# A change to a kernel

A Trainium2 kernel in Tile for eight cores. Each change is traced through the code before it is run; then its result is given, and at the end why.

## The inputs

From the reference program:

~~~python
kernel_name = 'mk_recurrent_d1_jaxref_r8_fd75f4'
~~~

The reference program's inputs, by name, type and shape, before any split over the cores:

~~~text
L0_attn_hidden: bfloat16 [2, 1024, 128]
L0_attn_norm1_w: bfloat16 [128]
L0_attn_norm2_w: bfloat16 [128]
L0_attn_g_wq: bfloat16 [128, 128]
L0_attn_g_kv_down: bfloat16 [128, 32]
L0_attn_g_k_up: bfloat16 [32, 32]
L0_attn_g_v_up: bfloat16 [32, 32]
L0_attn_g_wo: bfloat16 [128, 128]
L0_attn_l_wq: bfloat16 [128, 128]
L0_attn_l_wk: bfloat16 [128, 32]
L0_attn_l_wv: bfloat16 [128, 32]
L0_attn_l_wo: bfloat16 [128, 128]
L0_ffn_router_weight: bfloat16 [8, 128]
L0_ffn_router_bias: bfloat16 [8]
L0_ffn_gate_up_proj: bfloat16 [8, 512, 128]
L0_ffn_gate_up_proj_bias: bfloat16 [8, 512]
L0_ffn_down_proj: bfloat16 [8, 128, 256]
L0_ffn_down_proj_bias: bfloat16 [8, 128]
~~~

## The kernel

This version passes the check below.

~~~python
import numpy as np
import ml_dtypes
import concourse.bass as bass
from concourse import mybir
F32 = mybir.dt.float32
I32 = mybir.dt.int32
BF = mybir.dt.bfloat16
AF = mybir.ActivationFunctionType
ALU = mybir.AluOpType
AX = mybir.AxisListType
CORES = ("core_a", "core_b", "hbm")
G4 = ("core_b", "hbm")
GROUPS = [list(range(8))]
def input_shard_spec():
    return {
        "L0_attn_hidden": ("core_a", None, None),
        "L0_attn_g_wq": (None, G4),
        "L0_attn_g_k_up": (None, G4),
        "L0_attn_g_v_up": (None, G4),
        "L0_ffn_gate_up_proj": (CORES, None, None),
        "L0_ffn_gate_up_proj_bias": (CORES, None),
        "L0_ffn_down_proj": (CORES, None, None),
    }
def _rope_table(pos, base):
    inv = 1.0 / base ** (np.arange(0, 8, 2, dtype=np.float32) / np.float32(8))
    ang = pos[:, None].astype(np.float32) * inv[None, :].astype(np.float32)
    c, s = np.cos(ang), np.sin(ang)
    C = np.repeat(c, 2, axis=1)
    S = np.stack([-s, s], axis=-1).reshape(len(pos), 8)
    return np.stack([C, S], axis=1).astype(np.float32)
def _tables():
    g = _rope_table(np.arange(1024), 1000000.0).reshape(8, 128, 2, 8).transpose(1, 0, 2, 3)
    l = _rope_table(np.arange(288), 10000.0).reshape(3, 96, 2, 8).transpose(1, 0, 2, 3)
    cons = np.zeros((128, 176), np.float32)
    cons[:, :128] = g.reshape(128, 128)
    cons[:96, 128:] = l.reshape(96, 48)
    per = np.zeros((8, 128, 336), ml_dtypes.bfloat16)
    flags = np.zeros((8, 128, 8), np.float32)
    for c in range(8):
        b, j = divmod(c, 4)
        flags[c, :, 4 * b:4 * b + 4] = 1.0
        for kt, (q0, w) in enumerate(QW):
            kk = 96 * kt + np.arange(96)[:, None]
            qq = q0 + np.arange(w)[None, :]
            d = qq - kk
            m = (d >= 0) & (d < 32)
            if j == 0:
                m &= kk >= 32
            per[c, :96, QOFF[kt]:QOFF[kt] + w] = m
    per[:, :, 320:336] = flags.view(ml_dtypes.bfloat16)
    return cons, per
QW = ((32, 96), (96, 128), (192, 96))
QOFF = (0, 96, 224)
SCALE = float(1 / np.sqrt(8))
PMAX = float(7.0 * (1.0 + np.tanh(0.851 * 7.0)))
LATE = 5
BOUND_G = 16.0
BOUND_L = 16.0
def kernel(tc, ins, outs):
    nc = tc.nc
    cons_np, per_np = _tables()
    dr = dict(cons=nc.inline_tensor(cons_np, name="ropec"), per=nc.inline_tensor(per_np, name="percore"))
    with tc.sbuf_pool(name="sb", bufs=1) as sb, tc.sbuf_pool(name="wk", bufs=2) as wk, \
            tc.psum_pool(name="ps", bufs=1) as ps:
        aw = sb.tile([128, 8, 768], BF, name="aw")
        got = sb.tile([32, 8, 288], BF, name="got")
        ao = sb.tile([128, 8, 256], BF, name="ao")
        with tc.manual_schedule():
            with tc.collective(replica_groups=GROUPS, shared_outs=[aw[:], got[:], ao[0:64], ao[64:128]], sems=4) as cc:
                _body(tc, nc, ins, outs[0], dr, sb, wk, ps, cc, aw, got, ao)
def _body(tc, nc, ins, out, dr, sb, wk, ps, cc, aw, got, ao):
    V, A, T, P = nc.vector, nc.scalar, nc.tensor, nc.gpsimd
    x = ins["L0_attn_hidden"][0]
    r_w, r_a, *r_o = cc.sems
    def S_(dt=F32, n=1024):
        return ps.tile([128, n], dt, name="s", tag="s", bufs=2)
    def F_(dt=F32, n=512):
        return ps.tile([128, n], dt, name="f", tag="f", bufs=3)
    def tl(shape, dt, name):
        return sb.tile(shape, dt, name=name)
    def fill(eng, ap, val):
        two = np.array([val, val], ml_dtypes.bfloat16).view(np.float32)[0]
        eng.memset(ap.bitcast(F32), float(two))
    xa = tl([128, 8, 128], BF, "xa")
    xr = x.rearrange("(t p) d -> p t d", p=128)
    n1 = tl([128, 1], BF, "n1")
    wg = tl([128, 64], BF, "wg")
    kvu = tl([32, 16], BF, "kvu")
    cons = tl([128, 176], F32, "cons")
    nc.sync.dma_start(out=xa[:, 0:4], in_=xr[:, 0:4])
    nc.scalar.dma_start(out=n1[:], in_=ins["L0_attn_norm1_w"][:].unsqueeze(1))
    nc.sync.dma_start(out=wg[:, 32:64], in_=ins["L0_attn_g_kv_down"][:, :])
    nc.scalar.dma_start(out=wg[:, 0:32], in_=ins["L0_attn_g_wq"][:, :])
    nc.sync.dma_start(out=kvu[:, 0:8], in_=ins["L0_attn_g_k_up"][:, :])
    nc.scalar.dma_start(out=kvu[:, 8:16], in_=ins["L0_attn_g_v_up"][:, :])
    nc.sync.dma_start(out=xa[:, 4:8], in_=xr[:, 4:8])
    nc.sync.dma_start(out=cons[:], in_=dr["cons"][:, :])
    tabg = cons[:, 0:128].rearrange("p (t c d) -> p t c d", t=8, c=2)
    tabl = cons[0:96, 128:176].rearrange("p (t c d) -> p t c d", t=3, c=2)
    we = tl([128, 4, 128], BF, "we")
    wd = tl([128, 256], BF, "wd")
    gub = tl([128, 4], BF, "gub")
    nc.sync.dma_start(out=we[:], in_=ins["L0_ffn_gate_up_proj"][0].rearrange("(c p) d -> p c d", p=128))
    nc.sync.dma_start(out=gub[:], in_=ins["L0_ffn_gate_up_proj_bias"][0].rearrange("(c p) -> p c", p=128))
    nc.sync.dma_start(out=wd[:], in_=ins["L0_ffn_down_proj"][0])
    pid = nc.sync.partition_id()
    j = pid % 4
    xf = tl([128, 2, 128], BF, "xf")
    nc.sync.dma_start(out=xf[:], in_=x[bass.ds(j * 256, 256), :].rearrange("(p t) d -> p t d", t=2))
    xh = tl([32, 128], BF, "xh")
    nc.sync.dma_start(out=xh[:], in_=x[bass.ds((j * 256 + 992) % 1024, 32), :])
    rw = tl([8, 128], BF, "rw")
    nc.sync.dma_start(out=rw[:], in_=ins["L0_ffn_router_weight"][:, :])
    rb = tl([1, 8], BF, "rb")
    nc.sync.dma_start(out=rb[:], in_=ins["L0_ffn_router_bias"][:].unsqueeze(0))
    db = tl([8, 128], BF, "db")
    nc.sync.dma_start(out=db[:], in_=ins["L0_ffn_down_proj_bias"][:, :])
    per = tl([128, 336], BF, "per")
    nc.sync.dma_start(out=per[:], in_=dr["per"][bass.ds(pid, 1)].rearrange("o p f -> p (o f)"))
    flg = per[0:32, 320:336].bitcast(F32)
    wo4 = tl([32, 4, 128], BF, "wo4")
    nc.sync.dma_start(out=wo4[:], in_=ins["L0_attn_g_wo"].rearrange("(g p) d -> p g d", p=32))
    n2 = tl([128, 1], BF, "n2")
    nc.sync.dma_start(out=n2[:], in_=ins["L0_attn_norm2_w"][:].unsqueeze(1))
    wl = tl([128, 192], BF, "wl")
    nc.sync.dma_start(out=wl[:, 0:128], in_=ins["L0_attn_l_wq"][:, :])
    nc.sync.dma_start(out=wl[:, 128:160], in_=ins["L0_attn_l_wk"][:, :])
    nc.sync.dma_start(out=wl[:, 160:192], in_=ins["L0_attn_l_wv"][:, :])
    wo2 = tl([128, 128], BF, "wo2")
    nc.sync.dma_start(out=wo2[:], in_=ins["L0_attn_l_wo"][:, :])
    onec = tl([128, 1], BF, "onec")
    V.memset(onec[:], 1.0)
    scr = tl([128, 2], F32, "scr")
    A.activation(scr[:, 0:1], onec[:], AF.Sqrt)
    wm = tl([128, 512], BF, "wm")
    fill(V, wm[:], 0.0)
    eye = tl([128, 128], BF, "eye")
    fill(P, eye[:], 0.0)
    P.affine_select(out=eye[:], in_=eye[:], compare_op=ALU.not_equal, fill=1.0, base=0,
                    pattern=[[-1, 128]], channel_multiplier=1)
    cen = tl([128, 128], BF, "cen")
    V.tensor_scalar(cen[:], eye[:], -1.0 / 128, None, op0=ALU.add)
    zq = tl([128, 8, 4, 32], BF, "zq")
    zk = tl([128, 8, 4, 32], BF, "zk")
    va = tl([128, 8, 16], BF, "va")
    fill(V, zq[:].rearrange("p t h d -> p (t h d)"), 0.0)
    fill(V, zk[:].rearrange("p t h d -> p (t h d)"), 0.0)
    fill(P, va[:].rearrange("p t d -> p (t d)"), 1.0)
    cm = tl([128, 128], BF, "cm")
    fill(P, cm[:], 0.0)
    P.affine_select(out=cm[:], in_=cm[:], compare_op=ALU.is_ge, fill=-30000.0, base=0,
                    pattern=[[1, 128]], channel_multiplier=-1)
    kz = tl([128, 4, 1024], BF, "kz")
    eyef = tl([128, 128], F32, "eyef")
    P.tensor_copy(eyef[:], eye[:])
    one = tl([1, 128], BF, "one")
    P.memset(one[:], 1.0)
    mine = tl([32, 8, 288], BF, "mine")
    P.memset(mine[:, :, 0:32], 0.0)
    w2 = tl([128, 352], BF, "w2")
    n2f = tl([128, 1], F32, "n2f")
    wo8 = tl([32, 8, 128], BF, "wo8")
    zl = tl([96, 3, 4, 4, 32], BF, "zl")
    zlk = tl([96, 3, 4, 32], BF, "zlk")
    vl = tl([96, 3, 4, 160], BF, "vl")
    ol = tl([96, 160], BF, "ol")
    vl40 = vl[:].rearrange("p t g (i s) -> p t g i s", s=40)
    ol40 = ol[:].rearrange("p (i s) -> p i s", s=40)
    fill(P, zl[:].rearrange("p t i g d -> p (t i g d)"), 0.0)
    fill(P, zlk[:].rearrange("p t g d -> p (t g d)"), 0.0)
    fill(P, ol[:], 0.0)
    P.memset(ol40[:, :, 0:8], 1.0)
    fill(P, vl[:].rearrange("p t g c -> p (t g c)"), 0.0)
    acc = ps.tile([128, 512], F32, name="acc")
    def warm(n, w=512):
        for _ in range(n):
            T.matmul(acc[:, 0:w], lhsT=wm[:, 0:128], rhs=wm[:, 0:w], start=True, stop=True)
    def newton(y, u, p, n):
        it = wk.tile([128, 64], I32, name="rs_i")[0:p, 0:n]
        t1 = wk.tile([128, 64], F32, name="rs_t")[0:p, 0:n]
        V.tensor_single_scalar(it, u.bitcast(I32), 1, op=ALU.arith_shift_right)
        yield
        V.tensor_scalar(it, it, -1.0, float(0x5F3759DF), op0=ALU.mult, op1=ALU.add)
        yield
        y0 = it.bitcast(F32)
        for k in range(2):
            V.tensor_tensor(t1, y0, y0, op=ALU.mult)
            yield
            V.scalar_tensor_tensor(t1, t1, -0.5, u, op0=ALU.mult, op1=ALU.mult)
            yield
            V.scalar_tensor_tensor(y, t1, 1.5, y0, op0=ALU.add, op1=ALU.mult)
            yield
            y0 = y
    warm(4)
    mn = tl([128, 128], BF, "mn")
    V.tensor_scalar(mn[:], cen[:], n1[:], None, op0=ALU.mult)
    pw = F_()
    T.matmul(pw[0:32, 64:192], lhsT=wg[:, 32:64], rhs=mn[:], start=True, stop=True)
    T.matmul(pw[:, 0:32], lhsT=mn[:], rhs=wg[:, 0:32], start=True, stop=True)
    kdT = tl([32, 128], BF, "kdT")
    A.copy(kdT[:], pw[0:32, 64:192])
    w1 = tl([128, 88], BF, "w1")
    xT = tl([128, 1024], BF, "xT")
    qT = tl([128, 1024], BF, "qT")
    kT = tl([128, 1024], BF, "kT")
    st = tl([128, 11, 6], F32, "st")
    mv = tl([128, 11, 2], F32, "mv")
    uu = tl([128, 8, 6], F32, "uu")
    t5 = tl([128, 8], F32, "t5")
    rr = tl([128, 8, 6], F32, "rr")
    uo = tl([128, 3], F32, "uo")
    ro = tl([128, 3], F32, "ro")
    nm = tl([128, 3], F32, "nm")
    P.memset(uo[:], 1.0)
    sq = tl([128, 8, 40], F32, "sq")
    ra = tl([128, 8, 40], F32, "ra")
    rb_ = tl([128, 8, 40], F32, "rb_")
    ms = tl([128, 8, 5], F32, "ms")
    H = (slice(0, 4), slice(4, 8))
    qk4 = lambda ap: ap.rearrange("p t (h d) -> p t h d", d=8)
    tb = lambda hf, c: tabg[:, H[hf], c].unsqueeze(2).to_broadcast([128, 4, 5, 8])
    def xt_front(hf):
        p = F_(BF, 1024)
        for t in range(4):
            T.transpose(p[:, t * 128:(t + 1) * 128], xa[:, 4 * hf + t], eye[:])
        return p
    def stats(hf):
        for t in range(4 * hf, 4 * hf + 4):
            V.bn_stats(st[:, t], xa[:, t])
        for t in range(4 * hf, 4 * hf + 4):
            V.bn_aggr(mv[:, t], st[:, t])
    ppv = [S_()[:, 0:512].rearrange("p (t c) -> p t c", t=4) for _ in range(2)]
    def proj(hf):
        for t in range(4):
            T.matmul(ppv[hf][:, t, 0:88], lhsT=xT[:, (4 * hf + t) * 128:(4 * hf + t + 1) * 128], rhs=w1[:],
                     start=True, stop=True)
        A.activation(sq[:, H[hf]], ppv[hf][:, :, 0:40], AF.Square)
    p0 = xt_front(0)
    A.copy(xT[:, 0:512], p0[:, 0:512])
    stats(0)
    T.matmul(pw[:, 32:48], lhsT=kdT[:], rhs=kvu[:], start=True, stop=True)
    sw_in = pw[:, 0:40].rearrange("p (c two) -> p c two", two=2)
    sw_out = w1[:, 40:80].rearrange("p (c two) -> p c two", two=2)
    V.tensor_copy(sw_out[:, :, 0], sw_in[:, :, 1])
    V.tensor_copy(sw_out[:, :, 1], sw_in[:, :, 0])
    V.tensor_copy(w1[:, 0:40], pw[:, 0:40])
    V.tensor_copy(w1[:, 80:88], pw[:, 40:48])
    proj(0)
    p1 = xt_front(1)
    A.copy(xT[:, 512:1024], p1[:, 0:512])
    stats(1)
    proj(1)
    wc = tl([128, 4, 128], BF, "wc")
    P.tensor_tensor(wc[:], we[:], we[:, :, 0:1].to_broadcast([128, 4, 128]), op=ALU.subtract)
    P.tensor_copy(wc[:, 0:2, 0:1], gub[:, 0:2].unsqueeze(2))
    P.tensor_scalar(wc[:, 2:4, 0:1], gub[:, 2:4].unsqueeze(2), 1.0, None, op0=ALU.add)
    fill(P, kz[:].rearrange("p h n -> p (h n)"), 0.0)
    mw = tl([128, 768], BF, "mw")
    pe = F_(BF, 1024)
    for c in range(2):
        T.transpose(pe[:, 512 + c * 128:512 + (c + 1) * 128], wd[:, c * 128:(c + 1) * 128], eye[:])
    for c in range(4):
        T.transpose(pe[:, c * 128:(c + 1) * 128], wc[:, c], eye[:])
    V.tensor_reduce(ms[:, H[0]], qk4(sq[:, H[0]]), axis=AX.X, op=ALU.add)
    V.tensor_tensor(qk4(ra[:, H[0]]), qk4(ppv[0][:, :, 0:40]), tb(0, 0), op=ALU.mult)
    V.tensor_scalar(uu[:, :, 5], mv[:, 0:8, 1], 1.0 + 1e-6, 1e-11, op0=ALU.mult, op1=ALU.add)
    V.tensor_reduce(ms[:, H[1]], qk4(sq[:, H[1]]), axis=AX.X, op=ALU.add)
    V.tensor_scalar(t5[:], uu[:, :, 5], 1e-6, None, op0=ALU.mult)
    V.tensor_tensor(qk4(rb_[:, H[0]]), qk4(ppv[0][:, :, 40:80]), tb(0, 1), op=ALU.mult)
    V.scalar_tensor_tensor(uu[:, :, 0:5], ms[:], 0.125, t5[:].unsqueeze(2).to_broadcast([128, 8, 5]),
                           op0=ALU.mult, op1=ALU.add)
    P.tensor_tensor(ra[:, H[0]], ra[:, H[0]], rb_[:, H[0]], op=ALU.add)
    A.activation(rr[:], uu[:], AF.Sqrt)
    A.activation(scr[:, 1:2], onec[:], AF.Exp)
    A.copy(mw[:], pe[:, 0:768])
    inc_w = cc.remote_dma_broadcast_einops(aw[:], mw[:], remote_sem=r_w, repeat="R p f -> S p R f")
    V.tensor_tensor(qk4(ra[:, H[1]]), qk4(ppv[1][:, :, 0:40]), tb(1, 0), op=ALU.mult)
    rf = rr[:].rearrange("p t c -> p (t c)")
    V.reciprocal(rf, rf)
    okg = tl([128, 8, 5], F32, "okg")
    okb = tl([128, 40], BF, "okb")
    flagi = tl([1, 2], I32, "flagi")
    P.tensor_tensor(okg[:], rr[:, :, 0:5], rr[:, :, 0:5], op=ALU.mult)
    P.tensor_tensor(okg[:], okg[:], ms[:], op=ALU.mult)
    def norm_k(hf):
        V.tensor_tensor(zk[:, H[hf], :, 0:8], ra[:, H[hf], 32:40].unsqueeze(2).to_broadcast([128, 4, 4, 8]),
                        rr[:, H[hf], 4:5].unsqueeze(3).to_broadcast([128, 4, 4, 8]), op=ALU.mult)
    def norm_q(hf, eng=V):
        eng.tensor_tensor(zq[:, H[hf], :, 0:8], qk4(ra[:, H[hf]])[:, :, 0:4],
                          rr[:, H[hf], 0:4].unsqueeze(3).to_broadcast([128, 4, 4, 8]), op=ALU.mult)
    def norm_v(hf):
        V.tensor_tensor(va[:, H[hf], 0:8], ppv[hf][:, :, 80:88],
                        rr[:, H[hf], 5:6].to_broadcast([128, 4, 8]), op=ALU.mult)
    def turn(hf, z):
        pk = F_(BF, 1024)
        for t in range(4):
            T.transpose(pk[:, t * 128:(t + 1) * 128], z[:, 4 * hf + t].rearrange("p h d -> p (h d)"), eye[:])
        return pk
    norm_k(0)
    pk = turn(0, zk)
    norm_q(0)
    pq = turn(0, zq)
    A.copy(kT[:, 0:512], pk[:, 0:512])
    norm_v(0)
    for t in range(2):
        V.bn_stats(st[:, 8 + t], xf[:, t])
    V.bn_stats(st[0:32, 10], xh[:])
    V.tensor_copy(qT[:, 0:512], pq[:, 0:512])
    V.tensor_tensor(qk4(rb_[:, H[1]]), qk4(ppv[1][:, :, 40:80]), tb(1, 1), op=ALU.mult)
    norm_v(1)
    V.tensor_tensor(ra[:, H[1]], ra[:, H[1]], rb_[:, H[1]], op=ALU.add)
    norm_k(1)
    norm_q(1)
    xn = tl([128, 3, 128], F32, "xn")
    for t in range(2):
        V.bn_aggr(mv[:, 8 + t], st[:, 8 + t])
    V.bn_aggr(mv[0:32, 10], st[0:32, 10])
    V.tensor_scalar(uo[:, 0:2], mv[:, 8:10, 1], 1e-5, None, op0=ALU.add)
    V.tensor_scalar(uo[0:32, 2:3], mv[0:32, 10:11, 1], 1e-5, None, op0=ALU.add)
    for _ in newton(ro[:], uo[:], 128, 3):
        pass
    for t in range(2):
        V.tensor_scalar(xn[:, t], xf[:, t], mv[:, 8 + t, 0:1], ro[:, t:t + 1],
                        op0=ALU.subtract, op1=ALU.mult)
    V.tensor_scalar(xn[0:32, 2], xh[:], mv[0:32, 10, 0:1], ro[0:32, 2:3], op0=ALU.subtract, op1=ALU.mult)
    def prep1():
        pk, pq = turn(1, zk), turn(1, zq)
        yield
        V.tensor_copy(kT[:, 512:1024], pk[:, 0:512])
        V.tensor_copy(qT[:, 512:1024], pq[:, 0:512])
        for h in range(4):
            nc.sync.dma_start(out=kz[32 * h:32 * h + 32, h], in_=kT[32 * h:32 * h + 32, :])
        yield
    xnT = tl([128, 288], BF, "xnT")
    xnF = tl([128, 256], BF, "xnF")
    xnTf = tl([128, 288], F32, "xnTf")
    rwT = tl([128, 8], F32, "rwT")
    top = tl([128, 2, 8], F32, "top")
    cw = tl([128, 2, 8], F32, "cw")
    ew = tl([128, 2, 8], F32, "ew")
    nmx = tl([128, 2], F32, "nmx")
    ssum = tl([128, 2], F32, "ssum")
    cwh = tl([128, 2, 8], F32, "cwh")
    cwb = tl([128, 2, 8], BF, "cwb")
    cT = tl([8, 256], BF, "cT")
    y = tl([128, 2, 128], F32, "y")
    hT = tl([128, 8, 2, 256], BF, "hT")
    gg = tl([128, 2, 128], F32, "gg")
    def own():
        prw = F_(BF, 1024)
        T.transpose(prw[:, 0:8], rw[:], eye[0:8, 0:8])
        pxn = F_()
        T.transpose(pxn[:, 0:32], xn[0:32, 2], eyef[0:32, 0:32])
        for t in range(2):
            T.transpose(pxn[:, 32 + t * 128:160 + t * 128], xn[:, t], eyef[:])
        yield
        V.tensor_copy(rwT[:], prw[:, 0:8])
        V.tensor_copy(xnTf[:], pxn[:, 0:288])
        V.tensor_copy(xnF[:], xnTf[:, 32:288])
        P.memset(xnF[0:1, :], 1.0)
        P.tensor_copy(xnT[:, 0:32], xnTf[:, 0:32])
        P.tensor_copy(xnT[:, 32:288].rearrange("d (p t) -> d t p", t=2),
                      xnTf[:, 32:288].rearrange("d (t p) -> d t p", t=2))
        yield
        plg = F_()
        for t in range(2):
            T.matmul(plg[:, t * 8:t * 8 + 8], lhsT=xnTf[:, 32 + t * 128:160 + t * 128], rhs=rwT[:],
                     start=True, stop=False)
            T.matmul(plg[:, t * 8:t * 8 + 8], lhsT=one[0:1, :], rhs=rb[:], start=False, stop=True)
        for t in range(2):
            V.max(top[:, t], plg[:, t * 8:t * 8 + 8])
        V.tensor_single_scalar(okb[:], okg[:].rearrange("p t c -> p (t c)"), BOUND_G, op=ALU.is_le)
        P.tensor_scalar(nmx[:], top[:, :, 0], -1.0, None, op0=ALU.mult)
        yield
        for t in range(2):
            A.activation(ew[:, t], plg[:, t * 8:t * 8 + 8], AF.Exp, bias=nmx[:, t:t + 1])
        yield
        for t in range(2):
            V.scalar_tensor_tensor(cw[:, t], plg[:, t * 8:t * 8 + 8], top[:, t, 3:4], ew[:, t],
                                   op0=ALU.is_ge, op1=ALU.mult)
        V.tensor_reduce(ssum[:], cw[:], axis=AX.X, op=ALU.add)
        V.reciprocal(ssum[:], ssum[:])
        V.tensor_tensor(cwb[:], cw[:], ssum[:].unsqueeze(2).to_broadcast([128, 2, 8]), op=ALU.mult)
        V.tensor_scalar(ssum[:], ssum[:], 0.5, None, op0=ALU.mult)
        V.tensor_tensor(cwh[:], cw[:], ssum[:].unsqueeze(2).to_broadcast([128, 2, 8]), op=ALU.mult)
        yield
        pct = F_(BF, 1024)
        for t in range(2):
            T.transpose(pct[0:8, t * 128:(t + 1) * 128], cwb[:, t], eye[:])
        V.tensor_copy(cT[:], pct[0:8, 0:256])
        yield
        py = F_()
        for t in range(2):
            T.matmul(py[:, t * 128:(t + 1) * 128], lhsT=cT[:, t * 128:(t + 1) * 128], rhs=db[:],
                     start=True, stop=True)
        V.tensor_copy(y[:], py[:, 0:256].rearrange("p (t d) -> p t d", t=2))
        yield
    def ffn():
        cc.wait_inc(r_w, inc_w, acquire=[aw[:]])
        pg, pu, po, th, uc, wide = {}, {}, {}, {}, {}, {}
        def st_a(e, dst, o):
            if e < LATE or e == 7:
                dst[e] = F_()
            else:
                if o == 256:
                    wide[e] = S_()
                dst[e] = wide[e][:, 2 * o:2 * o + 512]
            for c in range(2):
                T.matmul(dst[e][:, c * 256:(c + 1) * 256], lhsT=aw[:, e, o + c * 128:o + (c + 1) * 128],
                         rhs=xnF[:], start=True, stop=True)
        def st_b(e):
            th[e] = wk.tile([128, 512], BF, name="th")
            A.activation(th[e][:], pg[e][:], AF.Tanh, scale=0.851)
            uc[e] = wk.tile([128, 512], BF, name="uc")
            if e < LATE:
                V.tensor_scalar(uc[e][:], pu[e][:], 8.0, -6.0, op0=ALU.min, op1=ALU.max)
            else:
                A.copy(uc[e][:], pu[e][:])
                V.tensor_scalar(uc[e][:], uc[e][:], 8.0, -6.0, op0=ALU.min, op1=ALU.max)
        def st_c1(e):
            g = wk.tile([128, 512], BF, name="gm")
            V.scalar_tensor_tensor(g[:], th[e][:], 1.0, pg[e][:], op0=ALU.add, op1=ALU.mult)
            V.tensor_scalar(g[:], g[:], PMAX, None, op0=ALU.min)
            return g
        def st_c2(e, g):
            (P if e < LATE else V).tensor_tensor(hT[:, e].rearrange("p c n -> p (c n)"), g[:], uc[e][:], op=ALU.mult)
        def st_c(e):
            st_c2(e, st_c1(e))
        def st_d(e):
            po[e] = F_()
            for t in range(2):
                for c in range(2):
                    T.matmul(po[e][:, t * 128:(t + 1) * 128], lhsT=hT[:, e, c, t * 128:(t + 1) * 128],
                             rhs=aw[:, e, 512 + c * 128:512 + (c + 1) * 128], start=(c == 0), stop=(c == 1))
        def st_e(e):
            if e < LATE - 2:
                for t in range(2):
                    V.scalar_tensor_tensor(y[:, t], po[e][:, t * 128:(t + 1) * 128], cwh[:, t, e:e + 1], y[:, t],
                                           op0=ALU.mult, op1=ALU.add)
                return
            yt = wk.tile([128, 2, 128], F32, name="yt")
            for t in range(2):
                A.activation(yt[:, t], po[e][:, t * 128:(t + 1) * 128], AF.Copy, scale=cwh[:, t, e:e + 1])
            P.tensor_tensor(y[:], y[:], yt[:], op=ALU.add)
        for e in range(LATE):
            st_a(e, pu, 256)
            if e > 1:
                st_e(e - 2)
            yield
            st_a(e, pg, 0)
            yield
            st_b(e)
            if e > 0:
                st_d(e - 1)
            yield
            if e == LATE - 1:
                g = st_c1(e)
            else:
                st_c(e)
                yield
        for e in (LATE, LATE + 1):
            st_a(e, pu, 256)
            st_a(e, pg, 0)
        yield "gate"
        st_c2(LATE - 1, g)
        for k in range(LATE, 10):
            if k < 8:
                st_b(k)
            st_e(k - 2)
            if k < 8:
                st_c(k)
            if k == LATE + 1:
                st_a(7, pu, 256)
                st_a(7, pg, 0)
            if k < 9:
                st_d(k - 1)
            yield
        thy = tl([128, 2, 128], F32, "thy")
        A.activation(thy[:], y[:], AF.Tanh, scale=0.5)
        V.scalar_tensor_tensor(gg[:], thy[:], 1.0, y[:], op0=ALU.add, op1=ALU.mult)
    def local_weights():
        P.tensor_copy(n2f[:], n2[:])
        P.tensor_scalar(w2[:, 0:160], wl[:, 0:160], n2f[:], None, op0=ALU.mult)
        P.tensor_scalar(w2[:, 320:352], wl[:, 160:192], n2f[:], None, op0=ALU.mult)
        w2i = w2[:, 0:160].rearrange("p (c two) -> p c two", two=2)
        w2s = w2[:, 160:320].rearrange("p (c two) -> p c two", two=2)
        yield
        P.tensor_copy(w2s[:, :, 0], w2i[:, :, 1])
        P.tensor_copy(w2s[:, :, 1], w2i[:, :, 0])
        yield
        for b in range(2):
            P.tensor_tensor(wo8[:, 4 * b:4 * b + 4], wo4[:],
                            flg[:, 4 * b:4 * b + 4].unsqueeze(2).to_broadcast([32, 4, 128]), op=ALU.mult)
            yield
    accv = acc[:, 0:288].rearrange("p (q h c) -> p q h c", q=8, h=4)
    att = tl([128, 8, 4, 8], BF, "att")
    rden = tl([128, 8, 4], F32, "rden")
    def score(qc, kb, hp):
        off = max(0, kb * 128 - qc * 512)
        w = 512 - off
        qs = qc * 512 + off
        sc = S_()
        scv = sc[:].rearrange("p (h c) -> p h c", h=2)
        diag = kb >= 4 * qc
        for i in range(2):
            h = 2 * hp + i
            rows = slice(32 * h, 32 * h + 32) if qc == 0 else slice(0, 128)
            kk = kT if qc == 0 else kz[:, h]
            T.matmul(scv[:, i, 0:w], lhsT=kk[rows, kb * 128:(kb + 1) * 128], rhs=qT[rows, qs:qs + w],
                     start=True, stop=not diag)
        if diag:
            for i in range(2):
                T.matmul(scv[:, i, 0:128], lhsT=eye[:], rhs=cm[:], start=False, stop=True)
        pt = wk.tile([128, 2, 512], BF, name="pt", bufs=5)
        A.activation(pt[:, :, 0:w], scv[:, :, 0:w], AF.Exp, scale=SCALE)
        return off, w, pt
    def close(jj):
        qs = slice(2 * jj, 2 * jj + 2)
        V.reciprocal(rden[:, qs], accv[:, qs, :, 8])
        V.tensor_tensor(att[:, qs], accv[:, qs, :, 0:8], rden[:, qs].unsqueeze(3).to_broadcast([128, 2, 4, 8]),
                        op=ALU.mult)
        yield
        pt = F_(BF, 1024)
        for t in range(2):
            T.transpose(pt[0:32, t * 128:(t + 1) * 128], att[:, 2 * jj + t].rearrange("p h d -> p (h d)"), eye[:])
        yield
        V.tensor_copy(mine[:, jj, 32:288], pt[0:32, 0:256])
        if jj < 3:
            V.tensor_copy(mine[:, jj + 1, 0:32], pt[0:32, 224:256])
        P.tensor_copy(mine[:, 4 + jj, 32:288], mine[:, jj, 32:288])
        if jj < 3:
            P.tensor_copy(mine[:, jj + 5, 0:32], mine[:, jj + 1, 0:32])
        yield
    g_p1, g_own, g_ffn, g_lw = prep1(), own(), ffn(), local_weights()
    steps = [(qc, kb, hp) for qc in range(2) for kb in range(4 * qc + 4) for hp in range(2)]
    plan = {0: [g_p1], 1: [g_p1], 2: [], 3: [g_own], 4: [g_own], 5: [g_own, g_lw]}
    for si in range(6, 24):
        plan[si] = [g_own, g_ffn, g_lw] if si < 10 else [g_own, g_ffn]
    done = {}
    nxt = 0
    gate = False
    for si, (qc, kb, hp) in enumerate(steps):
        while nxt < len(steps) and nxt <= si + 2:
            done[nxt] = score(*steps[nxt])
            nxt += 1
        off, w, pt = done.pop(si)
        for i in range(2):
            h = 2 * hp + i
            for q in reversed(range(off // 128, 4)):
                qt = 4 * qc + q
                T.matmul(accv[:, qt, h], lhsT=pt[:, i, q * 128 - off:(q + 1) * 128 - off], rhs=va[:, kb, 0:9],
                         start=(si == 0 and i == 0 and q == 3), stop=(kb == qt), skip_group_check=True)
        if si == 9:
            T.matmul(acc[0:1, 288:328], lhsT=onec[:], rhs=okb[:], start=False, stop=True, skip_group_check=True)
        if si == 12:
            with nc.allow_low_precision(reason="whole numbers up to 5120"):
                V.tensor_reduce(flagi[:, 0:1], acc[0:1, 288:328], axis=AX.X, op=ALU.add)
        for g in plan[si]:
            if g is g_ffn:
                if not gate:
                    gate = next(g) == "gate"
            else:
                next(g, None)
        if hp == 1 and kb >= 4 * qc and kb % 2 == 1:
            g = close(kb // 2)
            for d in range(1, 4):
                plan.setdefault(si + d, []).insert(0, g)
    for si in range(24, 27):
        for g in plan.get(si, []):
            next(g, None)
    while not gate:
        gate = next(g_ffn) == "gate"
    fg = nc.values_load(flagi[0:1, 0:1], min_val=0, max_val=128 * 40)
    with tc.If(fg < 128 * 40):
        _safe_global(tc, V, A, T, P, tl, wk, acc, att, rden, mine, qT, kz, va, eye)
    inc_a = cc.remote_dma_broadcast_einops(got[:], mine[:], remote_sem=r_a, rearrange="R p S f -> S p R f")
    for _ in g_lw:
        pass
    next(g_ffn)
    px = F_()
    T.matmul(px[:, 0:288], lhsT=eye[:], rhs=xnT[:], start=True, stop=False)
    cc.wait_inc(r_a, inc_a, acquire=[got[:]])
    for r in range(8):
        T.matmul(px[:, 0:288], lhsT=wo8[:, r], rhs=got[:, r], start=False, stop=(r == 7))
    x1T = tl([128, 288], BF, "x1T")
    V.tensor_copy(x1T[:], px[:, 0:288])
    x1q = tl([128, 288], BF, "x1q")
    V.tensor_tensor(x1q[:], x1T[:], x1T[:], op=ALU.mult)
    next(g_ffn)
    pa, pb = S_(), S_()
    pl = [pa[0:96, 0:512], pa[0:96, 512:1024], pb[0:96, 0:512]]
    for t in range(3):
        T.matmul(pl[t][:, 0:352], lhsT=x1T[:, t * 96:(t + 1) * 96], rhs=w2[:], start=True, stop=True)
    for t in range(3):
        T.matmul(pl[t][:, 352:353], lhsT=x1q[:, t * 96:(t + 1) * 96], rhs=onec[:], start=True, stop=True)
    sql = tl([96, 3, 160], F32, "sql")
    rl = tl([96, 3, 160], F32, "rl")
    rl2 = tl([96, 3, 160], F32, "rl2")
    ul = tl([96, 3, 21], F32, "ul")
    rrl = tl([96, 3, 21], F32, "rrl")
    msl = tl([96, 3, 20], F32, "msl")
    tl1 = tl([96, 3, 1], F32, "tl1")
    pv2 = pa[0:96].rearrange("p (t c) -> p t c", t=2)
    parts = ((slice(0, 2), pv2), (slice(2, 3), pb[0:96, 0:512].unsqueeze(1)))
    h8 = lambda ap: ap.rearrange("p t (h d) -> p t h d", d=8)
    for ts, pv in parts:
        A.activation(sql[:, ts], pv[:, :, 0:160], AF.Square)
    rope = []
    for ts, pv in parts:
        nt = ts.stop - ts.start
        tb = lambda c, ts=ts, nt=nt: tabl[:, ts, c].unsqueeze(2).to_broadcast([96, nt, 20, 8])
        rope.append(lambda ts=ts, pv=pv, tb=tb: V.tensor_tensor(h8(rl[:, ts]), h8(pv[:, :, 0:160]), tb(0), op=ALU.mult))
        rope.append(lambda ts=ts, pv=pv, tb=tb: V.tensor_tensor(h8(rl2[:, ts]), h8(pv[:, :, 160:320]), tb(1), op=ALU.mult))
    rope.append(lambda: V.tensor_tensor(rl[:], rl[:], rl2[:], op=ALU.add))
    for ts, pv in parts:
        V.tensor_scalar(ul[:, ts, 20:21], pv[:, :, 352:353], 1.0 / 128, 1e-6, op0=ALU.mult, op1=ALU.add)
    rope[0]()
    V.tensor_scalar(tl1[:], ul[:, :, 20:21], 1e-6, None, op0=ALU.mult)
    V.tensor_reduce(msl[:], h8(sql[:]), axis=AX.X, op=ALU.add)
    next(g_ffn)
    V.scalar_tensor_tensor(ul[:, :, 0:20], msl[:], 0.125, tl1[:].to_broadcast([96, 3, 20]),
                           op0=ALU.mult, op1=ALU.add)
    fill_in = rope[1:]
    for _ in newton(rrl[:].rearrange("p t c -> p (t c)"), ul[:].rearrange("p t c -> p (t c)"), 96, 63):
        if fill_in:
            fill_in.pop(0)()
    next(g_ffn)
    V.tensor_tensor(zlk[:, :, :, 0:8], rl[:, :, 128:160].rearrange("p t (g d) -> p t g d", g=4),
                    rrl[:, :, 16:20].unsqueeze(3).to_broadcast([96, 3, 4, 8]), op=ALU.mult)
    pk = F_(BF, 1024)
    for t in range(3):
        T.transpose(pk[:, t * 96:(t + 1) * 96], zlk[:, t].rearrange("p g d -> p (g d)"), eye[0:96, 0:96])
    okl = tl([96, 3, 20], F32, "okl")
    okm = tl([96, 60], BF, "okm")
    P.tensor_tensor(okl[:], rrl[:, :, 0:20], rrl[:, :, 0:20], op=ALU.mult)
    P.tensor_tensor(okl[:], okl[:], msl[:], op=ALU.mult)
    klT = tl([128, 288], BF, "klT")
    A.copy(klT[:], pk[:, 0:288])
    for t in range(3):
        V.tensor_tensor(zl[:, t, :, :, 0:8].rearrange("p i g d -> p g i d"),
                        rl[:, t, 0:128].rearrange("p (g i d) -> p g i d", g=4, i=4),
                        rrl[:, t, 0:16].rearrange("p (g i) -> p g i", g=4).unsqueeze(3)
                        .to_broadcast([96, 4, 4, 8]), op=ALU.mult)
    pq = [F_(BF, 1024), F_(BF, 1024)]
    qlT = tl([128, 4, 288], BF, "qlT")
    for t in range(3):
        for i in range(4):
            o = (i % 2) * 288 + t * 96
            T.transpose(pq[i // 2][:, o:o + 96], zl[:, t, i].rearrange("p g d -> p (g d)"), eye[0:96, 0:96])
    vln = tl([96, 3, 32], BF, "vln")
    A.copy(qlT[:, 2:4].rearrange("p i n -> p (i n)"), pq[1][:, 0:576])
    V.tensor_copy(qlT[:, 0:2].rearrange("p i n -> p (i n)"), pq[0][:, 0:576])
    for t in range(3):
        V.tensor_scalar(vln[:, t], pl[t][:, 320:352], rrl[:, t, 20:21], None, op0=ALU.mult)
    P.tensor_copy(vl40[:, :, :, :, 0:8],
                  vln[:].rearrange("p t (g d) -> p t g d", g=4).unsqueeze(3).to_broadcast([96, 3, 4, 4, 8]))
    V.tensor_single_scalar(okm[:], okl[:].rearrange("p t c -> p (t c)"), BOUND_L, op=ALU.is_le)
    nd = [acc, F_()]
    lsteps = [(kt, gh) for kt in range(3) for gh in range(2)]
    def lscore(kt, gh):
        q0, w = QW[kt]
        sc = S_()
        scv = sc[0:96].rearrange("p (g i c) -> p g i c", g=2, i=4)
        for i in range(4):
            for g2 in range(2):
                g = gh * 2 + g2
                T.matmul(scv[:, g2, i, 0:w], lhsT=klT[32 * g:32 * g + 32, kt * 96:(kt + 1) * 96],
                         rhs=qlT[32 * g:32 * g + 32, i, q0:q0 + w], start=True, stop=True)
        pt = wk.tile([96, 2, 4, 128], BF, name="ptl", bufs=5)
        A.activation(pt[:, :, :, 0:w], scv[:, :, :, 0:w], AF.Exp, scale=SCALE)
        mb = per[0:96, QOFF[kt]:QOFF[kt] + w].unsqueeze(1).unsqueeze(1).to_broadcast([96, 2, 4, w])
        V.tensor_tensor(pt[:, :, :, 0:w], pt[:, :, :, 0:w], mb, op=ALU.mult)
        return pt
    rdl = tl([128, 256], F32, "rdl")
    o2 = tl([128, 256], BF, "o2")
    fin = tl([128, 2, 128], F32, "fin")
    mo = tl([128, 2, 128], BF, "mo")
    def pv(kt, both):
        q0, w = QW[kt]
        for t in range(2):
            lo, hi = max(q0 - 32, 128 * t), min(q0 - 32 + w, 128 * t + 128)
            if lo >= hi:
                continue
            for i in range(4):
                for c, wt in ((0, lambda g: vl[:, kt, g, 32 * i:32 * i + 32]), (128, lambda g: ol[:, 32 * i:32 * i + 32])):
                    o = c + lo - 128 * t
                    for g in range(4):
                        T.matmul(nd[t][32 * g:32 * g + 32, o:o + hi - lo], lhsT=wt(g),
                                 rhs=both[g // 2][:, g % 2, i, lo - q0 + 32:hi - q0 + 32],
                                 start=(kt == t and i == 0 and c == 0), stop=(kt == t + 1 and i == 3),
                                 skip_group_check=True)
    def divide(t):
        o = slice(128 * t, 128 * t + 128)
        V.reciprocal(rdl[:, o], nd[t][:, 128:256])
        V.tensor_tensor(o2[:, o], nd[t][:, 0:128], rdl[:, o], op=ALU.mult)
    a0, a1 = lscore(0, 0), lscore(0, 1)
    T.matmul(nd[1][0:1, 300:360], lhsT=onec[0:96], rhs=okm[:], start=True, stop=True, skip_group_check=True)
    with nc.allow_low_precision(reason="whole numbers up to 5760"):
        V.tensor_reduce(flagi[:, 1:2], nd[1][0:1, 300:360], axis=AX.X, op=ALU.add)
    b0, b1 = lscore(1, 0), lscore(1, 1)
    pv(0, (a0, a1))
    c0, c1 = lscore(2, 0), lscore(2, 1)
    fl = nc.values_load(flagi[0:1, 1:2], min_val=0, max_val=96 * 60)
    with tc.If(fl < 96 * 60):
        _safe_local(tc, V, A, T, P, S_, tl, wk, nd, qlT, klT, vl, ol, per, eye, wm, (b0, b1, c0, c1))
    pv(1, (b0, b1))
    divide(0)
    pf = [F_()]
    half = (slice(0, 64), slice(64, 128))
    fin2, mo2, xf2, gg2 = (a[:].rearrange("p t d -> p (t d)") for a in (fin, mo, xf, gg))
    def out_x(h):
        for t in range(2):
            T.matmul(pf[h][half[h], t * 128:t * 128 + 128], lhsT=x1T[:, 32 + 128 * h + t:160 + 128 * h:2], rhs=eye[:],
                     start=(t == 0), stop=False, skip_group_check=True)
    def out_o(h):
        for t in range(2):
            T.matmul(pf[h][half[h], t * 128:t * 128 + 128], lhsT=o2[:, 128 * h + t:128 * h + 128:2], rhs=wo2[:],
                     start=False, stop=True, skip_group_check=True)
    def send(h):
        return cc.remote_dma_broadcast_einops(ao[half[h]], mo2[half[h]], remote_sem=r_o[h], repeat="R p f -> S p R f")
    pv(2, (c0, c1))
    out_x(0)
    out_o(0)
    for _ in g_ffn:
        pass
    V.scalar_tensor_tensor(fin2[half[0]], pf[0][half[0], 0:256], 0.5, gg2[half[0]], op0=ALU.mult, op1=ALU.mult)
    P.tensor_tensor(mo2[half[0]], fin2[half[0]], xf2[half[0]], op=ALU.add)
    inc0 = send(0)
    pf.append(F_())
    out_x(1)
    divide(1)
    out_o(1)
    for t in range(2):
        c = slice(128 * t, 128 * t + 128)
        V.scalar_tensor_tensor(fin2[half[1], c], pf[1][half[1], c], 0.5, gg2[half[1], c], op0=ALU.mult, op1=ALU.mult)
    for t, eng in ((0, P), (1, V)):
        c = slice(128 * t, 128 * t + 128)
        eng.tensor_tensor(mo2[half[1], c], fin2[half[1], c], xf2[half[1], c], op=ALU.add)
    inc1 = send(1)
    for h, inc in ((0, inc0), (1, inc1)):
        cc.wait_inc(r_o[h], inc, acquire=[ao[half[h]]])
        (nc.sync if h == 0 else nc.scalar).dma_start(
            out=out[:, :, :].rearrange("b n d -> (b n) d").rearrange("(r p t) d -> p r (t d)", r=8, t=2)[half[h]], in_=ao[half[h]])
def _safe_global(tc, V, A, T, P, tl, wk, acc, att, rden, mine, qT, kz, va, eye):
    wide = tl([128, 2048], BF, "sg_w")
    P.memset(wide[:], 0.0)
    P.affine_select(out=wide[:], in_=wide[:], compare_op=ALU.is_ge, fill=-1e30, base=1024,
                    pattern=[[-1, 2048]], channel_multiplier=1)
    kzf = kz[:].rearrange("p h n -> p (h n)")
    sx = acc[:].bitcast(BF)
    so = tl([128, 288], F32, "sg_o")
    with tc.For_i(0, 8, 1) as t, tc.For_i(0, 4, 1) as h:
        sm = wk.tile([128, 1024], F32, name="sg_s", bufs=1)
        for c in range(2):
            T.matmul(acc[:], lhsT=qT[:, bass.ds(t * 128, 128)], rhs=kzf[:, bass.ds(h * 1024 + 512 * c, 512)],
                     start=True, stop=True)
            A.copy(sm[:, 512 * c:512 * c + 512], acc[:])
        V.tensor_tensor(sm[:], sm[:], wide[:, bass.ds(1024 - t * 128, 1024)], op=ALU.add)
        mx = wk.tile([128, 1], F32, name="sg_m", bufs=1)
        V.reduce_max(mx[:], sm[:], axis=AX.X)
        V.tensor_scalar(mx[:], mx[:], -SCALE, None, op0=ALU.mult)
        pr = wk.tile([128, 1024], BF, name="sg_p", bufs=1)
        A.activation(pr[:], sm[:], AF.Exp, bias=mx[:], scale=SCALE)
        for kb in range(8):
            T.transpose(sx[:, kb * 128:(kb + 1) * 128], pr[:, kb * 128:(kb + 1) * 128], eye[:])
        ps = wk.tile([128, 1024], BF, name="sg_t", bufs=1)
        A.copy(ps[:], sx)
        for kb in range(8):
            T.matmul(acc[:, 0:9], lhsT=ps[:, kb * 128:(kb + 1) * 128], rhs=va[:, kb, 0:9],
                     start=(kb == 0), stop=(kb == 7))
        A.copy(so[:, bass.ds(t * 36 + h * 9, 9)], acc[:, 0:9])
    sov = so[:].rearrange("p (q h c) -> p q h c", q=8, h=4)
    V.reciprocal(rden[:], sov[:, :, :, 8])
    V.tensor_tensor(att[:], sov[:, :, :, 0:8], rden[:].unsqueeze(3).to_broadcast([128, 8, 4, 8]), op=ALU.mult)
    for t in range(8):
        T.transpose(sx[0:32, t * 128:(t + 1) * 128], att[:, t].rearrange("p h d -> p (h d)"), eye[:])
    at = tl([32, 4, 256], BF, "sg_a")
    A.copy(at[:].rearrange("p j n -> p (j n)"), sx[0:32])
    P.tensor_copy(mine[:, 0:4, 32:288], at[:])
    P.tensor_copy(mine[:, 1:4, 0:32], at[:, 0:3, 224:256])
    P.tensor_copy(mine[:, 4:8], mine[:, 0:4])
def _safe_local(tc, V, A, T, P, S_, tl, wk, nd, qlT, klT, vl, ol, per, eye, wm, later):
    for pt in later:
        P.memset(pt[:], 0.0)
    klz = tl([128, 4, 288], BF, "sl_k")
    vz = tl([96, 3, 4, 4, 128], BF, "sl_v")
    oz = tl([96, 4, 4, 128], BF, "sl_o")
    mk = tl([96, 3, 288], BF, "sl_m")
    for z in (klz, vz, oz, mk):
        P.memset(z[:], 0.0)
    for g in range(4):
        rows = slice(32 * g, 32 * g + 32)
        P.tensor_copy(klz[rows, g], klT[rows])
        P.tensor_copy(oz[:, g, :, rows], ol[:, 0:128].rearrange("p (i c) -> p i c", c=32))
        P.tensor_copy(vz[:, :, g, :, rows], vl[:, :, g, 0:128].rearrange("p t (i c) -> p t i c", c=32))
    for kt in range(3):
        q0, w = QW[kt]
        P.tensor_copy(mk[:, kt, q0:q0 + w], per[0:96, QOFF[kt]:QOFF[kt] + w])
    wide = tl([128, 384], F32, "sl_w")
    tr = S_(BF, 2048)
    for t in range(2):
        for c in range(2):
            o = 192 * t + 96 * c
            T.transpose(tr[:, o:o + 96], mk[:, t + c, 32 + 128 * t:160 + 128 * t], eye[0:96, 0:96])
    V.tensor_scalar(wide[:], tr[:, 0:384], 1e30, -1e30, op0=ALU.mult, op1=ALU.add)
    for dst in nd:
        T.matmul(dst[:, 0:256], lhsT=wm[:, 0:128], rhs=wm[:, 0:256], start=True, stop=True, skip_group_check=True)
    qlf = qlT[:].rearrange("p i n -> p (i n)")
    klf = klz[:].rearrange("p g n -> p (g n)")
    vzf = [vz[:, kt].rearrange("p g i c -> p (g i c)") for kt in range(3)]
    ozf = oz[:].rearrange("p g i c -> p (g i c)")
    with tc.For_i(0, 4, 1) as g, tc.For_i(0, 4, 1) as i:
        sc = S_()
        for t in range(2):
            T.matmul(sc[:, 192 * t:192 * t + 192], lhsT=qlf[:, bass.ds(i * 288 + 32 + 128 * t, 128)],
                     rhs=klf[:, bass.ds(g * 288 + 96 * t, 192)], start=True, stop=True)
        sm = wk.tile([128, 2, 192], F32, name="sl_s", bufs=1)
        A.copy(sm[:].rearrange("p t k -> p (t k)"), sc[:, 0:384])
        V.tensor_tensor(sm[:], sm[:], wide[:].rearrange("p (t k) -> p t k", t=2), op=ALU.add)
        mx = wk.tile([128, 2], F32, name="sl_x", bufs=1)
        V.tensor_reduce(mx[:], sm[:], axis=AX.X, op=ALU.max)
        V.tensor_scalar(mx[:], mx[:], -SCALE, None, op0=ALU.mult)
        pr = wk.tile([128, 2, 192], BF, name="sl_p", bufs=1)
        for t in range(2):
            A.activation(pr[:, t], sm[:, t], AF.Exp, bias=mx[:, t:t + 1], scale=SCALE)
        pT = S_(BF, 2048)
        for t in range(2):
            for c in range(2):
                o = 256 * t + 128 * c
                T.transpose(pT[0:96, o:o + 128], pr[:, t, 96 * c:96 * c + 96], eye[:])
        ps = wk.tile([96, 512], BF, name="sl_t", bufs=1)
        A.copy(ps[:], pT[0:96, 0:512])
        for t in range(2):
            for c in range(2):
                o = 256 * t + 128 * c
                for d, wt in ((0, vzf[t + c]), (128, ozf)):
                    T.matmul(nd[t][:, d:d + 128], lhsT=wt[:, bass.ds(g * 512 + i * 128, 128)],
                             rhs=ps[:, o:o + 128], start=False, stop=True, skip_group_check=True)
~~~

## The check

Each version is built for the chip and then run in the instruction-level simulator with its race detector on. The run must end, and the outputs must be finite and agree with the reference within bounds. A version can fail by a data race, a semaphore race, a deadlock, NaN or inf, wrong values, a read of memory that it has not written, or a refusal by the build. The simulator fills memory that was never written with NaN and refuses most reads of bytes that still belong to an earlier tile. Tile gives a tile its slot at its first write; tiles of one tag take their slots in the order in which the code first writes them, while other ready work may be reordered; a deadlock over slots is found when the kernel is built. The race detector takes semaphore waits and drains, with what follows from them, as order. Queue order serves between TensorE's matmuls and transposes, except in the row-tile case below; on another engine it does not order a compute instruction's write after an earlier compute instruction's read, whatever the distance. It also counts as data races, when nothing orders them, two engines on one PSUM bank and 32-partition quadrant, reads included; two matmuls from different row tiles of one tiling mode into one bank and quadrant; and two Pool instructions in which different Q7 cores both read or both write the same 16 partitions, the cores being counted from each operand's start partition. A wait on an engine's compute instruction covers its earlier compute instructions. Most reads of SBUF or PSUM bytes last written under another tensor's name are refused, padding included.

## Change 1, to the kernel above

~~~diff
--- before.py
+++ after.py
@@ -54,8 +54,8 @@
 SCALE = float(1 / np.sqrt(8))
 PMAX = float(7.0 * (1.0 + np.tanh(0.851 * 7.0)))
 LATE = 5
-BOUND_G = 16.0
-BOUND_L = 16.0
+BOUND_G = 1.0
+BOUND_L = 1.0
 def kernel(tc, ins, outs):
     nc = tc.nc
     cons_np, per_np = _tables()
@@ -687,7 +687,7 @@
                     for g in range(4):
                         T.matmul(nd[t][32 * g:32 * g + 32, o:o + hi - lo], lhsT=wt(g),
                                  rhs=both[g // 2][:, g % 2, i, lo - q0 + 32:hi - q0 + 32],
-                                 start=(kt == t and i == 0 and c == 0), stop=(kt == t + 1 and i == 3),
+                                 start=(kt == 0 and i == 0 and c == 0), stop=(kt == t + 1 and i == 3),
                                  skip_group_check=True)
     def divide(t):
         o = slice(128 * t, 128 * t + 128)
@@ -699,6 +699,7 @@
         V.tensor_reduce(flagi[:, 1:2], nd[1][0:1, 300:360], axis=AX.X, op=ALU.add)
     b0, b1 = lscore(1, 0), lscore(1, 1)
     pv(0, (a0, a1))
+    T.matmul(nd[1][:, 0:256], lhsT=wm[:, 0:128], rhs=wm[:, 0:256], start=True, stop=True, skip_group_check=True)
     c0, c1 = lscore(2, 0), lscore(2, 1)
     fl = nc.values_load(flagi[0:1, 1:2], min_val=0, max_val=96 * 60)
     with tc.If(fl < 96 * 60):
~~~

### Trace

1. Hunk by hunk.
 - `BOUND_G`, `BOUND_L` 16.0 to 1.0: the thresholds behind `okb`, `okm`, `flagi` and the two `tc.If` tests.
 - `pv`: `start=(kt == t ...)` becomes `start=(kt == 0 ...)`, for `nd[0]` (`acc`) and `nd[1]` (an `f` slot).
 - Added matmul: zeros from `wm` into `nd[1][:, 0:256]`, after `pv(0)`.

2. Bounds. `uu` is 0.125·`ms` plus a small term, and `rr` becomes its reciprocal root, so `okg = rr*rr*ms` is close to 8 for ordinary rows. With 16 all 5120 entries count; with 1 almost none do. `fg < 128 * 40` holds. `ul` has the same form, so `fl < 96 * 60` holds too. Both safe bodies now execute on every core.

3. `pv` trips.
 - kt=0: queries 0..96, so t=0 takes lo=0, hi=96 and t=1 has lo=128 >= hi=96 and is skipped. `nd[0]` starts as before.
 - kt=1: 64..192, so t=0 gets columns 64..128 and t=1 gets 0..64.
 - kt=2: 160..256, so t=1 gets 32..128.
 `nd[1]` now never gets `start` in `pv`. Who sets its bits? The added matmul, 128 rows, `start=True`, columns 0:256: zero data and bits set. Later `start=False` writes add to zero, as the Trainium skill's PSUM page states. Closed.

4. Does the added matmul disturb the flag at `nd[1][0:1, 300:360]`? It does not write those columns, and the `V.tensor_reduce` read of that bank is traced first, so Tile orders the two engines. `wm` is zeroed by `fill(V, wm[:], 0.0)`; bf16 operands, 256 columns, one bank: legal. The old start at kt=1 would have cleared bits after `_safe_local` and overwritten its sums with zeros; that is now gone.

5. `_safe_global` values. The mask is 1024 + p - c; the slice at 1024 - 128t gives 128t + p - c' >= 0, causal; t=0 ends at 2048, t=7 begins at 128. `kzf` holds head h only in its own 32 rows, so the 128-row product picks one head. Transposes fill `sx`, 1024 bf16 = 2 KiB, one bank of the same tensor. `so` columns t*36+h*9 cover 0..287. `mine` blocks 0 to 3, halos and copies 4 to 7 match `close`. All Pool operands here start at partition 0. Closed.

6. `_safe_local` values. t=0 uses keys 0..191 for queries 32..159; t=1 keys 96..287 for 160..287; a window of 32 fits. m*1e30-1e30 gives 0 or -1e30. `sc` uses 384 fp32, one bank. `nd` is zeroed, then accumulated with `start=False`; zeroed `later` tiles then add nothing in `pv(1)` and `pv(2)`. For g=0, i=0 the denominator is `oz`, ones in the row's eight columns. Finite and right.

7. Pool order in `_safe_local`. `P.memset(z[:], 0.0)` on `klz` starts at 0, so core 2 writes partitions 32..47. For g=1, `P.tensor_copy(klz[rows, g], klT[rows])` starts at 32 on both operands: counted from the start, core 0 reads and writes 32..47. The memset and this copy share bytes of `klz`, so Tile has a write-after-write edge there, which a wait can close.

8. What of its neighbours? The g=0 copy into `vz[:, :, g, :, rows]` starts at 0 over 96 partitions; core 2 reads `vl` and writes `vz` at 32..47. The next Pool instruction is the g=1 `klz` copy, core 0 on 32..47. Different tiles, so no data edge joins them; a wait on the memset covers only what preceded the memset. Next, `oz[:, g, :, rows]` for g=1 reads `ol` from partition 0: core 2 on 32..47 again. g=2 repeats it at 64..95. The check counts different cores both writing the same 16 partitions. The Trainium skill's GPSIMD page says consecutive Pool instructions are no barrier between cores. No printed line waits between these copies. The suspicion stands under the check's wording, which speaks of partitions, not bytes.

9. Did the earlier kernel meet this? The branch was skipped with bound 16. Its one shifted Pool operation, `mo2[half[1], c]`, follows V's `fin2`, which depends on TensorE work behind the earlier Pool writes.

10. Remaining places: slots of `s`, `f` and `ptl` are unchanged, and both branches were built before. The riskiest point is step 8, met on every run now that `fl` is below 5760. The arithmetic is right, so the forecast is a data race on Pool in `_safe_local`; a pass remains possible if the detector requires shared bytes.

Verdict before the run: it fails with a data race (chance of passing: 42 in 100).

### Result

The version passed the check.

## Why change 1 passed

A near version produced NaN or inf:

~~~text
concourse.bass_interp.WorkerFailure: Worker process crashed during simulation: 1 (exit code 1), 2 (exit code 1), 3 (exit code 1), 4 (exit code 1), 5 (exit code 1), 6 (exit code 1), 7 (exit code 1), 8 (exit code 1)
Worker 1 raised bass_rust.NonfiniteError: rdl_1112 has 16384 nonfinite elements, 100%
(The other workers' errors are in this exception's `raised`, and on stderr.)
~~~

From that version to this one:

~~~diff
--- before.py
+++ after.py
@@ -688,5 +688,5 @@
                         T.matmul(nd[t][32 * g:32 * g + 32, o:o + hi - lo], lhsT=wt(g),
                                  rhs=both[g // 2][:, g % 2, i, lo - q0 + 32:hi - q0 + 32],
-                                 start=(kt == t and i == 0 and c == 0), stop=(kt == t + 1 and i == 3),
+                                 start=(kt == 0 and i == 0 and c == 0), stop=(kt == t + 1 and i == 3),
                                  skip_group_check=True)
     def divide(t):
@@ -700,4 +700,5 @@
     b0, b1 = lscore(1, 0), lscore(1, 1)
     pv(0, (a0, a1))
+    T.matmul(nd[1][:, 0:256], lhsT=wm[:, 0:128], rhs=wm[:, 0:256], start=True, stop=True, skip_group_check=True)
     c0, c1 = lscore(2, 0), lscore(2, 1)
     fl = nc.values_load(flagi[0:1, 1:2], min_val=0, max_val=96 * 60)
~~~

With the bounds at 1.0, `okg` and `okl` sit near 8, so `_safe_local` runs on the test inputs. It zeroes both `nd` tiles with `start=True`, then adds every numerator and denominator with `start=False`. `pv(1)` and `pv(2)` follow with `later` zeroed and must only add zeros.

In the near version, `start=(kt == t and i == 0 and c == 0)` fires for `nd[1]` at kt=1, after the fallback. By the Trainium skill's PSUM page, such a matmul clears the written bits of the whole bank in each quadrant it writes. Four matmuls, one per g, cover all four quadrants. The next writes without start then overwrite: columns 128..192 at kt=1 and the remainder up to 256 at kt=2 become zero. `V.reciprocal(rdl[:, o], nd[t][:, 128:256])` then divides by zero in 128 x 128 = 16384 elements, the message's 100%. The message does not say which half; `divide(1)` is likely, since `nd[0]` starts at kt=0, before the branch.

`start=(kt == 0 ...)` removes that clear, since t=1 is skipped at kt=0. The added matmul zeroes columns 0:256 and sets their bits before the branch, so the path without the fallback also starts from zero.

The trace in hindsight. Step 8 forecast a race that the run did not report. It paired the g=0 copy into `vz[:, :, g, :, rows]` with `P.tensor_copy(klz[rows, g], klT[rows])` for g=1. The core count is right (core 2, then core 0, on 32..47), and the check's wording does speak of partitions. These copies share no tile: one reads `vl` and writes `vz`, the other reads `klT` and writes `klz`. The `oz` copy likewise reads `ol`. The overlapping pair is the `klz` memset and the `klz` copy, which step 7 had closed through Tile's write-after-write edge. The pass does not show whether the detector needs shared bytes or whether a wait that is not printed orders these copies. It says nothing about the chip.

Steps 3 and 4 had the real risk and its closing line. They did not carry on to say that the starting kernel holds the same wrong start, protected only because bound 16.0 left the branch untaken on these inputs.

To carry over. When a rarely taken branch accumulates into PSUM that later matmuls also write, check for any `start` in that bank and quadrant after the branch. For a Pool core pair that shares partitions but no bytes, a pass here does not show that the pair is safe on the chip.
